# A change to a kernel

A Trainium2 kernel in raw Bass. Each change is traced through the code before it is run; then its result is given, and at the end why.

## The inputs

From the reference program:

~~~python
kernel_name = 'mk_gnn_ffn_d4_gnn_r16_9f5d5f'
~~~

The reference program's inputs, by name, type and shape:

~~~text
x: float32 [625, 768]
src: int32 [10000]
dst: int32 [10000]
edge_type_3: int32 [10000]
node_type_3: int32 [625]
L0_gnn_t: float32 []
L0_gnn_W1: float32 [768, 1536]
L0_gnn_b1: float32 [1536]
L0_gnn_bn_gamma: float32 [1536]
L0_gnn_bn_beta: float32 [1536]
L0_gnn_bn_mean: float32 [1536]
L0_gnn_bn_var: float32 [1536]
L0_gnn_W2: float32 [1536, 768]
L0_gnn_b2: float32 [768]
L0_ffn_gate_w: float32 [8, 768]
L0_ffn_w1: float32 [8, 768, 192]
L0_ffn_b1: float32 [8, 192]
L0_ffn_w2: float32 [8, 192, 768]
L0_ffn_b2: float32 [8, 768]
L1_gnn_W1: float32 [768, 768]
L1_gnn_b1: float32 [768]
L1_gnn_W2: float32 [768, 768]
L1_gnn_b2: float32 [768]
L1_ffn_router_w: float32 [8, 768]
L1_ffn_w1: float32 [8, 128, 768]
L1_ffn_w2: float32 [8, 768, 128]
L2_gnn_W1: float32 [1024, 768]
L2_gnn_att_src1: float32 [8, 128]
L2_gnn_att_dst1: float32 [8, 128]
L2_gnn_b1: float32 [1024]
L2_gnn_W2: float32 [768, 1024]
L2_gnn_att_src2: float32 [1, 768]
L2_gnn_att_dst2: float32 [1, 768]
L2_gnn_b2: float32 [768]
L2_ffn_slot_params: float32 [768, 8, 4]
L2_ffn_scale: float32 []
L2_ffn_W_down: float32 [8, 768, 96]
L2_ffn_b_down: float32 [8, 96]
L2_ffn_W_up: float32 [8, 96, 768]
L2_ffn_b_up: float32 [8, 768]
L3_gnn_node_emb: float32 [3, 128]
L3_gnn_w_rel1: float32 [3, 896, 896]
L3_gnn_w_root1: float32 [896, 896]
L3_gnn_b1: float32 [896]
L3_gnn_w_rel2: float32 [3, 896, 768]
L3_gnn_w_root2: float32 [896, 768]
L3_gnn_b2: float32 [768]
L3_gnn_w_rel3: float32 [3, 768, 768]
L3_gnn_w_root3: float32 [768, 768]
L3_gnn_b3: float32 [768]
L3_ffn_gate_w: float32 [8, 768]
L3_ffn_w1: float32 [8, 768, 192]
L3_ffn_b1: float32 [8, 192]
L3_ffn_w2: float32 [8, 192, 768]
L3_ffn_b2: float32 [8, 768]
~~~

## The kernel

This version passes the check below. Parts that the changes do not touch are left out, as marked.

~~~python
import numpy as np
import concourse.bass as bass
import concourse.mybir as mybir
from concourse.alu_op_type import AluOpType as ALU
from contextlib import ExitStack
f32, f32r = mybir.dt.float32, mybir.dt.float32r
bf16, i16, i32, u32 = mybir.dt.bfloat16, mybir.dt.int16, mybir.dt.int32, mybir.dt.uint32
ACT = mybir.ActivationFunctionType
AX = mybir.AxisListType
P = 128
NODES, D = 625, 768
NT, TN = 5, 125
NP = NODES + 1
CH = [(0, 312), (312, 314)]
WIDE = 314
KD = D // P
EDGES = 10000
ET = EDGES // TN
HALF = NP // 2
FRACTION = 2.0 ** -12
SPAN_TILES = (28, 28, 24)
SPANS = len(SPAN_TILES)
SPAN_FIRST = tuple(sum(SPAN_TILES[:i]) for i in range(SPANS))
OFFSET = 0.4375
assert sum(SPAN_TILES) == ET and SPANS == 3 and SPAN_TILES[-1] // 4 > 5
# ... lines 26 to 31 stand in the diff
R_STAGGER = (0, 1, 3, 4, 6, 7, 9)
R_ENDS = (20, 49)
R_RANKS = len(R_BANKS)
R_DRAINS = SPANS * R_RANKS
def r_first(p, r):
    return R_ENDS[p - 1] + R_STAGGER[r] + 1 if p else 0
def r_last(p, r):
    return R_ENDS[p] + R_STAGGER[r] if p < SPANS - 1 else ET - 1
assert 3 * R_NARROW <= 512 and all((r_last(p, r) - r_first(p, r) + 1) * TN * FRACTION - OFFSET < 0.5
                                   for p in range(SPANS) for r in range(R_RANKS))
LASTS = (SPANS - 1) * 5
# ... lines 43 to 62 left out
HALF_ROWS, LATER_ROWS = 314, 312
# ... lines 64 to 96 left out
FIRST_UNIT, at = {}, 0
# ... lines 98 to 103 left out
COLS, at = {}, 0
# ... lines 105 to 116 left out
    first = [(0, 0), (0, 1), (1, 0), (1, 1)] if c == 0 else [(0, 0), (1, 0), (0, 1), (1, 1)]
# ... lines 118 to 125 left out
def plan_groups():
# ... lines 127 to 129 left out
    spare, user = list(range(8)), {}
    left = []
    def add(label, idx, sem, value, held=False, b=None):
# ... lines 133 to 141 left out
        spare.extend(where[label, i][0] for i in n)
    def turned_behind(label, sem, following, first=0, between=None):
# ... lines 144 to 164 left out
    def several(label, n, sem, first=0, per=1):
# ... lines 166 to 200 left out
    def pairs(label, first=0, n=2):
# ... lines 202 to 204 left out
    spare = [1, 2, 7, 0, 3, 4, 5, 6]
# ... lines 206 to 226 left out
    for c in range(4):
        for n, half in half_tiles(c):
# ... lines 229 to 239 left out
            if i == min(SOURCES_AT):
                spare = [b for b in spare if b not in (4, 5, 6, 7)]
            for h in SOURCES_AT.get(i, ()):
                spare.extend(SOURCE_BANKS[h % 2])
                sources("g2p", h, SOURCE_BANKS[h % 2])
                spare = [b for b in spare if b not in (4, 5, 6, 7)]
# ... lines 246 to 251 left out
    spare.extend((4, 5, 6, 7))
# ... lines 253 to 261 left out
    for c in range(2):
# ... lines 263 to 274 left out
            pairs("g2q_uvT")
            pairs("g2q_uvB", 0, 4)
# ... lines 277 to 282 stand in the diff
    several("f2_dispatch", 1, "f2_dispatch_read")
    several("f2_combineT", 2, "f2_combineT_read")
    several("f2_tilde", 2, "f2_tilde_read")
    several("f2_tildeT", 1, "f2_tildeT_read")
    several("f2_hidden", 2, "f2_hidden_read")
# ... lines 288 to 293 stand in the diff
        def types(feed, c):
            if key == "g3a":
# ... lines 296 to 329 left out
    return groups, where, {group: at for at, group in enumerate(closing)}
# ... lines 331 to 391 left out
def network(nc, x_in, edges_in, wa, wb, wc, cols_in, bias_in, rows_in, att_in, scalars_in, w_down_in,
            w_up_in, emb_in, types_in, w1_in, w2_in, heads_in, out):
    ctx = ExitStack()
    with ctx:
        sems = {}
        def S(event):
            name = FAMILY.get(event, (event, 0))[0]
            if name not in sems:
                sems[name] = ctx.enter_context(nc.semaphore(name))
            return sems[name]
        def E(event, count):
            return S(event), count + FAMILY.get(event, (event, 0))[1]
# ... lines 404 to 406 left out
        top = [start]
        def up32(n):
            return -(-n // 32) * 32
        def region(nbytes):
            off = top[0]
# ... lines 412 to 415 left out
        def at_(name, shape, dt, off):
            return nc.alloc_sbuf_tensor_at(name, shape, dt, offset=off)
# ... lines 418 to 420 left out
        XT = region(2 * up32(K1 * NP * 4) + 64)
        HT = region(2 * 12 * NP * 4)
        NM = region(2 * NT * D1 * 4 + 64)
# ... lines 424 to 429 left out
        xn = at_("xn", [TN, NT, D], f32, HT)
# ... lines 431 to 436 left out
        acc = at_("acc", [TN, NT, D1], f32, HT)
        rel = at_("rel", [TN, RELS, NT, NP], f32r, HT + 17920)
        OH = HT + 17920 + up32(RELS * NT * NP * 4)
        assert OH <= NM
        OSLOTS = 4
        src_hot = at_("src_hot", [P, OSLOTS, NODES], bf16, XT)
        dst_hot = at_("dst_hot", [P, OSLOTS, WIDE], bf16, XT + up32(OSLOTS * NODES * 2))
# ... lines 444 to 446 left out
        h1 = at_("h1", [TN, NT, HEADS, HD], f32, NM)
        mask_off = NM + NT * HEADS * HD * 4
        maskT = at_("maskT", [TN, NT, 2 * HALF_ROWS], bf16, mask_off)
        gat_small = mask_off + up32(NT * 2 * HALF_ROWS * 2)
        h2_hi = at_("h2_hi", [TN, NT, 2 + D], f32r, NM)
        h2_lo = [at_(f"h2_lo{c}", [TN, NT, 386 - 2 * c], f32r, NM + 15424 + c * 7744) for c in range(2)]
        prob = [at_(f"prob{i}", [TN, NT, NP], f32, XT + i * up32(NT * NP * 4)) for i in range(2)]
        uB = [at_(f"uB{i}", [TN, 2, NP], f32, XT + 2 * up32(NT * NP * 4) + i * up32(2 * NP * 4)) for i in range(2)]
        prob_early = [at_(f"prob_early{i}", [TN, NT, NP], f32, (ht_lo_off, HT)[i] + 7488) for i in range(2)]
        uB_early = [at_(f"uB_early{i}", [TN, 2, NP], f32, (ht_lo_off, HT)[i]) for i in range(2)]
# ... lines 457 to 460 left out
        last_lo = at_("last_lo", [TN, NT, NP], f32r, XT)
        last_hi = at_("last_hi", [TN, NT, NP], f32r, XT + up32(NT * NP * 4))
        folded_1 = at_("folded_1", [P, KD, 64], f32r, xt_lo_off + 15360)
        folded_2 = at_("folded_2", [P, HEADS, 64], f32r, HT + 8 * NP * 4 + 7520)
        w1_first = at_("w1_first", [P, 6, D], f32, XT + 15360)
        w2_rows = at_("w2_rows", [P, HEADS, D], f32, HT + 15360)
        att_2 = at_("att_2", [P, 2, D], f32, HT + 39936)
        fold_junk = at_("fold_junk", [P, 2, D], f32, HT + 46080)
        lesser = at_("lesser", [TN, 3, NP], f32, HT + 8 * NP * 4)
        w_down = at_("w_down", [P, EXPERTS, KD, SLOT_H], f32, HT + 15360)
        w_up = at_("w_up", [P, KD, D], f32, HT + 15360 + 18432)
        own_slots = at_("own_slots", [P, KD, SLOTS], f32, NM + 34688)
# ... lines 473 to 478 stand in the diff
        bias = at_("bias", [P, D1], f32, bias_off)
        bias8 = at_("bias8", [P, D], f32, bias_off)
        TSLOTS = 6
        tmp_off = region(TSLOTS * WIDE * 4)
        tmp = at_("tmp", [P, TSLOTS, WIDE], f32, tmp_off)
        iota = new("iota", [TN, NP], i16)
# ... lines 485 to 487 left out
        nm_at = [NM]
        def nm_new(name, shape, dt):
            off = nm_at[0]
            nm_at[0] += up32(int(np.prod(shape[1:])) * 4)
            return at_(name, shape, dt, off)
# ... lines 493 to 499 left out
        assert nm_at[0] <= NM + 20480
# ... lines 501 to 503 left out
        e_int = at_("e_int", [P, 3, ET], i32, NM)
        edge = new("edge", [TN, 3, ET])
        small = new("small", [P, SMALL])
        sp_tmp = at_("sp_tmp", [P, KD, SLOTS], f32, tmp_off)
        sp_hi = at_("sp_hi", [P, KD, SLOTS], f32r, tmp_off + 5984)
        sp_lo = at_("sp_lo", [P, KD, SLOTS], f32r, tmp_off + 6752)
        used_small = [0]
        def sm(n):
            a = used_small[0]
            used_small[0] += n
            assert used_small[0] <= SMALL
# ... lines 515 to 525 left out
        sel8 = sm(SLOTS)
        a_cols, a_src5, a_max = sm(NT * 16), sm(NT * 8), sm(NT * 8)
        no_edge, slot_sum, unoffset = sm(NT), sm(KD * 4), sm(1)
# ... lines 529 to 535 stand in the diff
        through_lo = [at_(f"through_lo{c}", [TN, NT, chunk], f32r, NM + 9024 + 8960 * (1 + c)) for c in range(2)]
        types_K = at_("types_K", [P, NP], f32r, xt_lo_off + up32(KD * NP * 4))
        type_rows = [at_(f"type_rows{i}", [P, chunk], f32r, (HT + 57344, XT + up32(KD * NP * 4))[i]) for i in range(2)]
        rows_K = at_("rows_K", [P, NP], f32r, gat_small)
        uvT = [at_(f"uvT{i}", [P, NP], f32r, gat_small + (i + 1) * up32(NP * 4)) for i in range(2)]
        assert gat_small + 3 * up32(NP * 4) <= NM + 2 * NT * D1 * 4
        sel = at_("sel", [P, HEADS, P], f32r, ht_lo_off + 8 * NP * 4)
        uv = [at_(f"uv{i}", [TN, NT, 40], f32r, ht_lo_off + 8 * NP * 4 + 4096 + i * 800) for i in range(2)]
        w1_last = at_("w1_last", [P, 2, D], f32, tmp_off)
        att_1 = at_("att_1", [P, HEADS, 2 * HEADS], f32, tmp_off + 6144)
        fold_T = at_("fold_T", [2 * HEADS, D], f32, HT + 52224)
        mean = at_("mean", [TN, 2, NT, HEAD_DIM], f32, tmp_off)
        lead = KD * NP - KD * NP // 8 * 8
        edge_scores = [at_(f"edge_scores{i}", [TN, lead + 2 * HALF_ROWS], f32, (xt_lo_off, XT)[i] + (KD * NP - lead) * 4)
                       [:, lead:].rearrange("p (t c) -> p t c", t=2) for i in range(2)]
        head_T = at_("head_T", [P, NODES], f32, ht_lo_off + 8 * NP * 4 + 4096 + 1632)
        e_full = [at_(f"e_full{i}", [TN, D], f32, HT + 46080 + i * 3072) for i in range(2)]
        logits = at_("logits", [TN, NT, D], f32, HT + 15360)
        f2s = [NM]
# ... lines 555 to 561 stand in the diff
        dispatch = f2_new("dispatch", [TN, NT, SLOTS])
        logitsT = f2_new("logitsT", [SLOTS, NP])
        combine_K = f2_new("combine_K", [3 * SLOTS, NP], f32r)
        tilde, tildeT = f2_new("tilde", [SLOTS, D]), f2_new("tildeT", [P, KD, SLOTS])
        slot_hidden, hidden_T = f2_new("slot_hidden", [SLOTS, D]), f2_new("hidden_T", [P, KD, SLOTS])
# ... lines 567 to 579 stand in the diff
        rounded = at_("rounded", [TN, NT, HALF], f32, tmp_off)
        assert NT * HALF * 4 <= TSLOTS * WIDE * 4
        parts_off = XT + up32(OSLOTS * (NODES + 2 * HALF) * 2) + 704
        fraction_parts = at_("fraction_parts", [TN, NT, HALF], f32, up32(parts_off))
        assert up32(parts_off) + NT * HALF * 4 <= xt_lo_off
        fraction_sums = at_("fraction_sums", [TN, NT, HALF], f32, HT + 52224)
        dst_place = at_("dst_place", [TN, ET], f32, XT + up32(OSLOTS * (NODES + 2 * HALF) * 2) + 64)
        dst_adds = at_("dst_adds", [TN, ET], f32, XT + up32(OSLOTS * (NODES + 2 * HALF) * 2) + 64 + 320)
# ... lines 588 to 591 left out
        def bank(label, i):
            return banks[WHERE[label, i][0]]
        def r_view(buffer, d):
            s0, s1, wide = R_BANKS[d % R_RANKS]
            if wide:
                return buffer[0:TN, 0:R_WIDE]
            return buffer[0:TN, 0:(s1 - s0) * R_NARROW].rearrange("p (s n) -> p s n", n=R_NARROW)
# ... lines 599 to 604 stand in the diff
        def await_group(engine, label, i):
            engine.wait_ge(*E("group_closed", CLOSED[label, i] + 1))
        def f(ap):
# ... lines 608 to 652 left out
        def _(pool):
            pool.iota(iota[:], pattern=[[1, NP]], base=0, channel_multiplier=0).then_inc(S("consts"), 1)
            pool.iota(idx8[:, 0:8].bitcast(i32), pattern=[[1, 8]], base=0, channel_multiplier=0).then_inc(S("consts"), 1)
            pool.iota(idx8[:, 8:9].bitcast(i32), pattern=[[0, 1]], base=0, channel_multiplier=1).then_inc(S("consts"), 1)
# ... lines 657 to 702 left out
            n_shared = sum(len(units) for units in ROUNDED_AT.values())
            after = shared + n_shared
            ring_units(pool, UP_UNITS["g0"], shared - UP_UNITS["g0"], split(UNIT))
            for i, u in enumerate(range(shared, after)):
# ... lines 707 to 719 left out
            for base, step in ((0, 1), (SLOT_H - 1, -1)):
                pool.wait_ge(*E("consts", made))
                made += 1
                pool.affine_select(out=own_slots[:].rearrange("p j (e s) -> p j e s", s=4),
                                   in_=own_slots[:].rearrange("p j (e s) -> p j e s", s=4), compare_op=ALU.is_ge,
# ... lines 725 to 730 stand in the diff
        def _(act):
            def fill_bias(name, row, width):
# ... lines 733 to 789 left out
            def second_half(label, target, tiles=range(NT)):
                for s in tiles:
                    act.wait_ge(*E(label + "_fraction", LASTS - NT + s + 1))
                    act.activation(target[:, s, HALF:NP], fraction_sums[:, s], ACT.Identity,
                                   bias=unfraction[0:TN], scale=-1 / FRACTION).then_inc(S(label + "_counts_ready"), 1)
# ... lines 795 to 1001 left out
            def head_out(h):
# ... lines 1003 to 1009 left out
                act.activation(hT_hi[:, h, 0:NODES], head_T[:], ACT.Copy).then_inc(S("g2p_high"), 1)
# ... lines 1011 to 1041 left out
            def unit_rows(n):
# ... lines 1043 to 1047 left out
                act.activation(xn[:, n], x[0:TN, n], ACT.Identity, bias=centre[0:TN, n:n + 1],
                               scale=rstd[0:TN, n:n + 1]).then_inc(S("f2_xn"), 1)
            for n in range(NT - 1):
                unit_rows(n)
            tile_high("f2_xT", KD, 0)
            unit_rows(NT - 1)
            for n in range(1, NT):
                tile_high("f2_xT", KD, n)
            act.wait_ge(*E("slots_split", 1))
            act.dma_start(node_type_i[:], types_in.to_broadcast([P, NODES])).then_inc(S("types_loaded"), 16)
            act.dma_start(emb[:], emb_in).then_inc(S("emb_loaded"), 16)
# ... lines 1059 to 1082 left out
            def take(d):
                await_group(act, "R", d)
                if d >= R_RANKS:
                    act.wait_ge(*E("R_settled", d - R_RANKS + 1))
# ... lines 1087 to 1103 left out
            def counts_ready(i):
                act.wait_ge(*E("R_fraction", i - 2 * R_RANKS + 1))
                act.activation(r_target(rel[:, 1], i), r_target(r_fraction, i), ACT.Identity, bias=unfraction[0:TN],
                               scale=-1 / FRACTION).then_inc(S("R_counts_ready"), 1)
# ... lines 1108 to 1156 left out
        def _(dve):
            done = [0]
            def link(ins):
                done[0] += 1
                ins.then_inc(S("dve_step"), 1)
                dve.wait_ge(*E("dve_step", done[0]))
            TT, TS, STT = dve.tensor_tensor, dve.tensor_scalar, dve.scalar_tensor_tensor
# ... lines 1164 to 1222 left out
            def clear_pad(name):
                dve.memset(f(xT_hi[:, :, NODES:NP]), 0.0).then_inc(S(name), 1)
                dve.memset(f(xT_lo[:, :, NODES:NP]), 0.0).then_inc(S(name), 1)
# ... lines 1226 to 1238 left out
            def split_destinations():
                link(TS(dst_adds[:], edge[:, 1], float(HALF), None, ALU.is_ge))
                TS(dst_place[:], dst_adds[:], -float(HALF), None, ALU.mult).then_inc(S("dst_split"), 1)
                dve.wait_ge(*E("dst_split", 1))
                TT(dst_place[:], dst_place[:], edge[:, 1], ALU.add).then_inc(S("dst_split"), 1)
                TS(dst_adds[:], dst_adds[:], FRACTION - 1.0, 1.0, ALU.mult, ALU.add).then_inc(S("dst_split"), 1)
# ... lines 1245 to 1248 left out
            def one_hots(label, source, target, during):
                def hot(label, source, t, k):
                    TS(src_hot[0:TN, k], iota[:, 0:NODES], source[:, t:t + 1], None, ALU.is_equal
                       ).then_inc(S(label + "_hot"), 1)
                    TS(dst_hot[0:TN, k], iota[:, 0:HALF + 1], dst_place[:, t:t + 1], dst_adds[:, t:t + 1],
                       ALU.is_equal, ALU.mult).then_inc(S(label + "_hot"), 1)
# ... lines 1255 to 1368 left out
            def route(s):
# ... lines 1370 to 1423 left out
                if s != "f1":
                    dve.wait_ge(*E(s + "_rows_split", 1))
                    TS(bias8_signed[:], f(bias8_parts[:]), sign, None, ALU.mult).then_inc(S(s + "_rows_split"), 1)
# ... lines 1427 to 1429 left out
            def select_rows(s):
                target = select_last if s == "f3" else select
                link(dve.memset(f(target[:]), 0.0))
                for q in range(4):
                    rows = slice(32 * q, 32 * q + 4)
                    dve.tensor_copy(target[rows, 3 * q:3 * q + 3], f(pat[rows])).then_inc(S(s + "_select"), 1)
            def clear_before(s, event, count):
                dve.wait_ge(*E(event, count))
                dve.memset(cpad[:], 0.0).then_inc(S(s + "_cpad_clear"), 1)
                dve.memset(f(cT[:, NODES:NP]), 0.0).then_inc(S(s + "_cT_pad"), 1)
# ... lines 1440 to 1473 left out
            dve.memset(unfraction, SPANS * OFFSET / FRACTION).then_inc(S("offset_row"), 1)
# ... lines 1475 to 1487 left out
            def messages(span, q):
                if (span, q) == (0, 2):
# ... lines 1490 to 1492 left out
                    TS(stats[0:TN, NT:2 * NT], stats[0:TN, 0:NT], -1.0 / D, None, ALU.mult).then_inc(S("g0_mean"), 1)
# ... lines 1494 to 1496 left out
                    TS(bn_s, col("bn_var"), 1e-5, None, ALU.add).then_inc(S("bn_var"), 1)
# ... lines 1498 to 1542 left out
            await_group(dve, "A", SPANS * NT - 1)
            dve.wait_ge(*E("g0_num_low", NT))
            dve.memset(xT_full[:, :, NODES:NP], 0.0).then_inc(S("g0_xT_pad"), 1)
            for j in range(2 * KD + 2):
                if j < 2 * KD:
                    cn = CH[j // KD][1]
                    T, R = tmp[:, j % 3, 0:cn], tmp[:, 3 + j % 2, 0:cn]
                    dve.wait_ge(*E("g0_den_read", j + 1))
                    link(dve.reciprocal(R, R))
                    if j == 0:
                        fractions_end("A")
                        dve.memset(f(xT_hi[:, :, NODES:NP]), 0.0).then_inc(S("g0_xT_pad"), 1)
                        dve.wait_ge(*E("g0_xT_pad", 2))
                    await_group(dve, "g0_num", j)
                    TT(T, bank("g0_num", j)[:, 0:cn], R, ALU.mult).then_inc(S("g0_num_read"), 1)
                if 1 <= j <= 2 * KD:
                    i = j - 1
                    (c0, cn), ft = CH[i // KD], i % KD
                    T = tmp[:, i % 3, 0:cn]
# ... lines 1562 to 1610 left out
            for i in range(2 * NT + 1):
# ... lines 1612 to 1620 left out
                if i >= 1:
# ... lines 1622 to 1624 left out
                    TT(nm_lo[:, n, at], xn[:, n, at], f(nm_hi[:, n, at]), ALU.subtract).then_inc(S("g1b_nodes_low"), 1)
# ... lines 1626 to 1634 left out
            def edge_mask():
                for i in range(2 * NT):
# ... lines 1637 to 1643 left out
                    TS(maskT[:, d, later + a * TN + lead:later + b * TN], bank("g2_maskT", i)[0:TN, lead:(b - a) * TN],
                       0.0, FAR, ALU.is_equal, ALU.mult).then_inc(S("g2_masked"), 1)
# ... lines 1646 to 1670 left out
            def score_columns(layer):
# ... lines 1672 to 1678 left out
                TS(v8(a_src5), scores[:, :, 0], 0.2, None, ALU.mult).then_inc(S(layer + "_fifth"), 1)
            def shift_parts(layer, half, heads):
                four = slice(4 * half, 4 * half + 4)
                most, target = v8(a_max)[:, :, four], scores[:, :, 1, four]
# ... lines 1683 to 1732 left out
            def head_mean(h):
# ... lines 1734 to 1739 left out
                for i, (a, b) in enumerate(parts):
                    await_group(dve, "g2p_agg", 2 * h + i)
                    TS(total[:, a:b], sums(i)[:, :, HEAD_DIM], 1e-16, None, ALU.add).then_inc(S("g2p_sum"), 1)
# ... lines 1743 to 1750 left out
            def head_low(h):
                dve.wait_ge(*E("g2p_high", h + 1))
                TT(hT_lo[:, h, 0:NODES], head_T[:], f(hT_hi[:, h, 0:NODES]), ALU.subtract).then_inc(S("g2p_low"), 1)
            for h in range(HEADS + 3):
# ... lines 1755 to 1758 left out
                if h == 3:
                    for half in (hT_hi, hT_lo):
                        dve.memset(f(half[:, 0:HEADS, NODES:NP]), 0.0).then_inc(S("hT_pads"), 1)
# ... lines 1762 to 1775 left out
            def slot_parts():
                dve.wait_ge(*E("slots_norm", 1))
                link(TS(slot_sum, slot_sum, 1e-6, None, ALU.add))
# ... lines 1779 to 1783 left out
                link(TS(sp_tmp[:], sp_tmp[:], slot_scale, None, ALU.mult))
# ... lines 1785 to 1790 left out
            def second_low(c):
# ... lines 1792 to 1795 left out
                    dve.wait_ge(*E("g2q_uvB_read", 4))
                for n in range(NT):
# ... lines 1798 to 1804 stand in the diff
            for i in range(2 * NT):
                n, c = i % NT, i // NT
                at, total = slice(c * 384, (c + 1) * 384), sum8[0:TN, n:n + 1]
                await_group(dve, "g2q_agg", i)
                if c == 0:
                    link(TS(total, bank("g2q_agg", i)[0:TN, 0:1], 1e-16, None, ALU.add))
                    link(dve.reciprocal(total, total))
                STT(x[0:TN, n, at], bank("g2q_agg", i)[0:TN, 2 - 2 * c:386 - 2 * c], total, x[0:TN, n, at],
                    ALU.mult, ALU.add).then_inc(S("g2_x"), 1)
# ... lines 1814 to 1821 stand in the diff
                dve.wait_ge(*E("f2_std", n + 1))
                r = rstd[0:TN, n:n + 1]
# ... lines 1824 to 1830 left out
            for c, (c0, cn) in enumerate(CH):
# ... lines 1832 to 1835 left out
            dve.tensor_reduce(row_peak[:], logitsT[:, 0:NODES], AX.X, ALU.max, negate=True
# ... lines 1837 to 1854 left out
            for i, (a, b) in enumerate(((0, 4), (4, NT))):
                dve.wait_ge(*E("f2_combine_high", 2 * i + 2))
# ... lines 1857 to 1862 stand in the diff
                TS(tilde[:, c * 384:(c + 1) * 384], bank("f2_tilde", c)[0:SLOTS, 0:384], row_sum[:], None, ALU.mult
                   ).then_inc(S("f2_tilde_read"), 1)
# ... lines 1865 to 1886 stand in the diff
            TS(types_K[:, 0:NODES], node_type_i[:], rel_index[0:P], None, ALU.is_equal).then_inc(S("types_hot"), 1)
            dve.wait_ge(*E("emb_loaded", 16))
            link(dve.tensor_copy(emb_parts[:, 0], emb[:]))
            TT(emb_parts[:, 1], emb[:], f(emb_parts[:, 0]), ALU.subtract).then_inc(S("emb_split"), 1)
# ... lines 1891 to 1900 left out
            for c in range(2):
                dve.wait_ge(*E("f2_up_high", 2 * c + 2))
                at = slice(c * 384, (c + 1) * 384)
                TT(slot_out_K[SLOTS:2 * SLOTS, at], bank("f2_up", c)[0:SLOTS, 0:384], f(slot_out_K[0:SLOTS, at]),
                   ALU.subtract).then_inc(S("f2_up_read"), 1)
            for i in range(2 * NT):
                n, at = i % NT, slice(i // NT * 384, (i // NT + 1) * 384)
                await_group(dve, "f2_down", i)
                TT(x[0:TN, n, at], bank("f2_down", i)[0:TN, 0:384], x[0:TN, n, at], ALU.add).then_inc(S("f2_x"), 1)
            def settle_relations(d):
                taken, rounded_ = r_view(r_taken[:, d % R_RANKS], d), r_view(r_rounded[:, d % 3], d)
                whole, fraction = r_target(rel[:, 0], d), r_target(r_fraction, d)
                dve.wait_ge(*E("R_rounded", d + 1))
                if d < R_RANKS:
# ... lines 1915 to 1917 left out
                dve.wait_ge(*E("R_parts", d - R_RANKS + 1))
                dve.wait_ge(*E("R_settled", d - R_RANKS + 1))
                ins = TT(fraction, fraction, taken, ALU.add)
                if d >= 2 * R_RANKS:
                    ins.then_inc(S("R_fraction"), 1)
                else:
# ... lines 1924 to 1932 stand in the diff
                    link(last)
                    for n in range(NT):
                        last = dve.bn_aggr(moments[0:TN, 2 * n:2 * n + 2], stats[0:TN, 12 * n:12 * n + 12])
                elif i == 2 * NT + 1:
                    link(last)
                    TS(rstd[0:TN], moments[0:TN].rearrange("p (n k) -> p n k", k=2)[:, :, 1], LN_EPS, None, ALU.add
                       ).then_inc(S("g3_var"), 1)
                elif i == 2 * NT + 2:
                    dve.wait_ge(*E("g3_std", 1))
                    link(dve.reciprocal(rstd[0:TN], rstd[0:TN]))
                for n in range(NT):
                    if i == 2 * NT + 3 + n:
                        TS(acc[:, n, 0:D], x[0:TN, n], moments[0:TN, 2 * n:2 * n + 1], rstd[0:TN, n:n + 1],
                           ALU.subtract, ALU.mult).then_inc(S("g3_xn"), 1)
                for d in range(R_DRAINS - R_RANKS):
                    if t == r_last(d // R_RANKS, d % R_RANKS) + R_SLOTS + 1:
                        settle_relations(d)
            def turned_parts(key, k, n):
                at = slice(n * TN, (n + 1) * TN)
                for i, (a, b) in ((2 * n, (0, 4)), (2 * n + 1, (4, k))):
                    dve.wait_ge(*E(key + "_hT_high", i + 1))
                    rows = bank(key + "_hT", i)[:, 0:(b - a) * TN].rearrange("p (k n) -> p k n", n=TN)
                    if key == "g3a":
                        ins = TT(xT_lo[:, a:b, at], rows, f(xT_hi[:, a:b, at]), ALU.subtract)
                    else:
                        ins = STT(xT_lo[:, a:b, at], rows, 0.0, f(xT_hi[:, a:b, at]), ALU.max, ALU.subtract)
                    ins.then_inc(S(key + "_hT_low"), 1)
# ... lines 1960 to 1963 left out
            def settle_last(first, last):
                for d in range(R_DRAINS - R_RANKS + first, R_DRAINS - R_RANKS + last):
                    settle_relations(d)
            def other_relations():
                dve.wait_ge(*E("R_settled", R_DRAINS))
                dve.wait_ge(*E("R_counts_ready", R_RANKS))
# ... lines 1970 to 2018 left out
            await_group(dve, "R", R_DRAINS - 1)
# ... lines 2020 to 2056 left out
        def _(pe):
            def open_bank(label, i):
                b, user = WHERE[label, i]
                if user:
                    pe.wait_ge(*E(*user))
                return banks[b]
            closed = [0]
            def close(ins, label, i):
                assert CLOSED[label, i] == closed[0], (label, i)
                closed[0] += 1
                ins.then_inc(S("group_closed"), 1)
            past = [False]
            def tell_used(ins):
                if past[0]:
                    ins.then_inc(S("unit_used"), 1)
# ... lines 2072 to 2076 left out
            def turn_tile(label, src, k, n):
                for i, (a, b) in ((2 * n, (0, 4)), (2 * n + 1, (4, k))):
                    dst = open_bank(label, i)
                    for j in range(a, b):
                        last = pe.transpose(dst[:, (j - a) * TN:(j - a + 1) * TN], src[:, n, j * P:(j + 1) * P],
                                            ident[0:TN, 0:TN])
                    close(last, label, i)
            def transposes(label, src, k, ready, before=0):
                for n in range(NT):
                    pe.wait_ge(*E(ready, before + n + 1))
                    turn_tile(label, src, k, n)
# ... lines 2088 to 2164 left out
            def count_edges(label, before_last=None):
                def step(span, t, k, first=False, last_tile=False):
                    pe.wait_ge(*E(label + "_hot", t * 2 + (2 + 2 * SPAN_FIRST[span])))
                    rows = slice(0, TN + 1 if first else TN)
                    for s in range(NT):
                        if first:
                            open_bank(label, span * NT + s)
                        ins = pe.matmul(bank(label, span * NT + s)[0:TN, 0:HALF + 1],
# ... lines 2173 to 2176 left out
                    if not last_tile:
                        ins.then_inc(S(label + "_hot_used"), 1)
# ... lines 2179 to 2453 left out
            def last_scores(c, k):
                if (c, k) == LAST_TURN:
                    turn_head(HEADS - 1)
                elif (c, k) == LAST_ROWS:
# ... lines 2458 to 2461 left out
                elif (c, k) == LAST_SOURCES:
# ... lines 2463 to 2466 left out
                elif (c, k) == LAST_SHIFTS:
                    shift_rows("g2q", 0)
                elif (c, k) == LAST_SHIFT:
# ... lines 2470 to 2473 left out
            for i in range(2 * NT):
                n, c = i % NT, i // NT
                at = slice(386 * c, 386 + 384 * c)
                if i == NT:
                    pe.wait_ge(*E("g2_h2", 2 * NT))
                dst = open_bank("g2q_agg", i)
                to = slice(n * TN, (n + 1) * TN)
                for s in range(NT):
                    if i == 0:
                        pe.wait_ge(*E("g2q_prob", s + 1))
# ... lines 2484 to 2490 stand in the diff
                pe.wait_ge(*E("f2_xT_low", (6, 2 * NT)[c]))
                dst = open_bank("f2_logitsT", c)
                for k in range(KD):
# ... lines 2494 to 2511 stand in the diff
                for n in range(a, b):
                    last = pe.transpose(dst[0:SLOTS, (n - a) * TN:(n - a + 1) * TN], combine[:, n], ident[0:TN, 0:TN])
                close(last, "f2_combineT", i)
            pe.wait_ge(*E("f2_dispatch_read", 1))
            for c in range(2):
                dst = open_bank("f2_tilde", c)
                for n in range(NT):
                    last = pe.matmul(dst[0:SLOTS, 0:384], dispatch[:, n], xn[:, n, c * 384:(c + 1) * 384],
                                     start=n == 0, stop=n == NT - 1)
                close(last, "f2_tilde", c)
            def slots_turned(label, src, ready):
                dst = open_bank(label, 0)
                for j in range(KD):
                    if j in (0, KD // 2):
                        pe.wait_ge(*E(ready, 1 if j == 0 else 2))
                    last = pe.transpose(dst[:, j * SLOTS:(j + 1) * SLOTS], src[:, j * P:(j + 1) * P],
# ... lines 2528 to 2533 stand in the diff
                dst = open_bank("f2_hidden", c)
                for k in range(KD):
                    last = pe.matmul(dst[0:SLOTS, 0:384].rearrange("p (e h) -> p e h", h=SLOT_H), tildeT[:, k],
                                     w_down[:, 4 * c:4 * c + 4, k], start=k == 0, stop=k == KD - 1)
                close(last, "f2_hidden", c)
# ... lines 2539 to 2541 left out
            for c in range(2):
                seeded.append(open_bank("f2_up", c))
# ... lines 2544 to 2546 left out
            for c, dst in enumerate(seeded):
                at = slice(c * 384, (c + 1) * 384)
# ... lines 2549 to 2554 stand in the diff
                for n in range(NT):
# ... lines 2556 to 2581 stand in the diff
                head = kt if tile_ready is None else HEAD_UNITS * per
                own = range(1 if typed else 0, kt)
                order = [(j, n) for n in range(NT) for j in own if j < head] if tile_ready else []
# ... lines 2585 to 2587 left out
                def weights(j):
                    u, pos = divmod(relation_chunk(key, feed, c) * kt + j, per)
                    return u + FIRST_UNIT["d", key], pos, slice(pos * cw, (pos + 1) * cw)
                if typed:
# ... lines 2592 to 2595 left out
                    dst = open_bank("g3a_types", at)
                    close(three(dst[0:4, 0:cw], emb_parts[:, 0], emb_parts[:, 1], w_hi[:, u % RING, w], w_lo[:, u % RING, w],
# ... lines 2598 to 2600 left out
                for j, n in order:
                    u, pos, w = weights(j)
                    k, i, at = j - own[0], first + n, slice(n * TN, (n + 1) * TN)
                    if pos == 0 and n == 0:
                        pe.wait_ge(*E("unit_split", u + 1))
                    if k == 0:
                        if tile_ready:
                            tile_ready(n)
                        open_bank(label, i)
                    last = three(bank(label, i)[0:TN, 0:cw], xT_hi[:, k, at], xT_lo[:, k, at], w_hi[:, u % RING, w],
                                 w_lo[:, u % RING, w], k == 0, j == kt - 1 and not typed)
                    used = pos == per - 1 and n == NT - 1
                    if used and (typed or j < kt - 1):
# ... lines 2614 to 2659 left out
            for key, following in (("g3a", "g3b"), ("g3b", "g3c"), ("g3c", "f3")):
# ... lines 2661 to 2663 left out
                for step, r, c in RELATION_STEPS:
# ... lines 2665 to 2667 left out
                    if key == "g3a" and (r, c) == (0, 0):
                        pe.wait_ge(*E("R_settled", R_DRAINS))
                        pe.wait_ge(*E("R_counts_ready", R_RANKS))
# ... lines 2671 to 2760 left out
~~~

## The check

Each version is built for the chip and then run in the instruction-level simulator with its race detector on. The run must end, and the outputs must be finite and agree with the reference within bounds. A version can fail by a data race, a semaphore race, a deadlock, NaN or inf, wrong values, a read of memory that it has not written, or a refusal by the build. The simulator fills memory that was never written with NaN and refuses most reads of bytes that still belong to an earlier tile.

## Change 1, to the kernel above

~~~diff
--- before.py
+++ after.py
@@ -26,6 +26,7 @@
 assert max(SPAN_TILES) * TN < 4096 and max(SPAN_TILES) * TN * FRACTION - OFFSET < 0.5
 ROUNDER = 1.5 * 2.0 ** 23
 R_SLOTS = 8
+R_EARLY_RANKS = 4
 R_WIDE = 456
 R_NARROW = NP - R_WIDE
 R_BANKS = ((0, 1, True), (0, 3, False), (1, 2, True), (2, 3, True), (3, 4, True), (3, 5, False), (4, 5, True))
@@ -277,6 +278,7 @@
         closing.extend(ends)
         give_back("g2b", range(c * NT, (c + 1) * NT))
     several("g2q_agg", 2 * NT, "g2_x")
+    spare, counting = spare[:-R_EARLY_RANKS], spare[-R_EARLY_RANKS:]
     several("f2_xT", 2 * NT, "f2_xT_low")
     several("f2_logitsT", 2, "f2_logitsT_read")
     several("f2_logits", 1, "f2_logits_read")
@@ -288,6 +290,7 @@
     several("f2_hiddenT", 1, "f2_hiddenT_read")
     several("f2_up", 2, "f2_up_read")
     several("f2_down", 2 * NT, "f2_x")
+    spare = counting + spare
     several("R", R_DRAINS, "R_taken")
     several("g3a_hT", 2 * NT, "g3a_hT_low")
     for key, following in (("g3a", "g3b_hT"), ("g3b", "g3c_hT"), ("g3c", "f3_xT")):
@@ -473,6 +476,7 @@
         ADJ = top[0]
         adj = new("adj", [TN, NT, NP], f32r)
         raw = new("raw", [P, RING, UNIT_WIDE])
+        split_off = top[0]
         w_hi = new("w_hi", [P, RING, UNIT_WIDE], f32r)
         w_lo = new("w_lo", [P, RING, UNIT_WIDE], f32r)
         bias_off = region(D1 * 4)
@@ -529,7 +533,7 @@
         a_part = sm(NT * 4)
         rstd_1, spread = a_part[:, 0:NT], a_part[:, NT:2 * NT]
         idx8 = new("idx8", [P, NT * 8], u32)
-        emb = at_("emb", [P, 4], f32, tmp_off + 3200)
+        emb = at_("emb", [P, 4], f32, HT + 54752)
         emb_parts = new("emb_parts", [P, 2, 4], f32r)
         chunk = DOWN["g3a"][1]
         through_hi = [at_(f"through_hi{c}", [TN, NT, chunk + 2 - 2 * c], f32r, NM + c * 9024) for c in range(2)]
@@ -555,7 +559,7 @@
         def f2_new(name, shape, dt=f32):
             off = f2s[0]
             f2s[0] += up32(int(np.prod(shape[1:])) * 4)
-            assert f2s[0] <= NM + 34688
+            assert f2s[0] <= gat_small + 2 * up32(NP * 4)
             return at_(name, shape, dt, off)
         slot_logits = f2_new("slot_logits", [TN, NT, SLOTS])
         combine = f2_new("combine", [TN, NT, SLOTS])
@@ -567,13 +571,16 @@
         slot_out_K = f2_new("slot_out_K", [3 * SLOTS, D], f32r)
         col_peak, col_sum = f2_new("col_peak", [TN, NT]), f2_new("col_sum", [TN, NT])
         row_peak, row_sum = f2_new("row_peak", [SLOTS, 1]), f2_new("row_sum", [SLOTS, 1])
-        node_type_i = at_("node_type_i", [P, NODES], i32, tmp_off)
+        node_type_i = at_("node_type_i", [P, NODES], i32, HT + 52224)
         r_src = at_("r_src", [P, R_SLOTS, NODES], bf16, XT)
         r_dst = at_("r_dst", [P, R_SLOTS, NP], bf16, XT + up32(R_SLOTS * NODES * 2))
         r_fraction = at_("r_fraction", [TN, 2 + NT * NP], f32, HT + 17920 + NT * NP * 4 - 8)[:, 2:].rearrange(
             "p (n k) -> p n k", n=NT)
-        r_value = at_("r_value", [TN, 2, ET], f32, XT + 24000)
-        r_zeros = at_("r_zeros", [P, 3 * R_NARROW], bf16, XT + up32(R_SLOTS * NODES * 2) + up32(R_SLOTS * NP * 2))
+        r_value = at_("r_value", [TN, 2, ET], f32, HT + 58432)
+        early_off = [gat_small + 2 * up32(NP * 4)] + [tmp_off + 768 + i * 2560 for i in range(2)] + [split_off + i * 2560 for i in range(5)]
+        early = [at_(f"early{t}", [P, NP + NODES], bf16, off) for t, off in enumerate(early_off)]
+        r_zeros = at_("r_zeros", [P, 3 * R_NARROW], bf16, HT + 59072)
+        assert len(early_off) == R_SLOTS and 768 + 2 * 2560 <= 5984
         r_taken = at_("r_taken", [TN, R_RANKS, 512], f32, HT + 42976)
         r_rounded = at_("r_rounded", [TN, 3, 512], f32, tmp_off)
         assert 42976 + R_RANKS * 2048 <= 2 * 12 * NP * 4 and 3 * 2048 <= TSLOTS * WIDE * 4
@@ -599,6 +606,10 @@
         def r_target(counts, d):
             s0, s1, wide = R_BANKS[d % R_RANKS]
             return counts[:, s0, 0:R_WIDE] if wide else counts[:, s0:s1, R_WIDE:NP]
+        def r_hots(t):
+            if t < R_SLOTS:
+                return early[t][0:TN, NP:NP + NODES], early[t][0:TN, 0:NP]
+            return r_src[0:TN, t % R_SLOTS], r_dst[0:TN, t % R_SLOTS]
         def col(name, i=None):
             a, b = COLS[name]
             return cols[:, a:b] if i is None else cols[:, a + i:a + i + 1]
@@ -725,6 +736,7 @@
                                    fill=0.0, base=base, pattern=[[step * P, KD], [-step * SLOT_H, EXPERTS], [0, 4]],
                                    channel_multiplier=step).then_inc(S("consts"), 1)
             pool.wait_ge(*E("f2_x", 2 * NT))
+            pool.wait_ge(*E("R_hot_used", R_SLOTS))
             ring_units(pool, UNITS_A, UNITS_B, split(UNIT_WIDE, n_shared))
             ring_units(pool, UNITS_A + UNITS_B, UNITS_C, split(UNIT, n_shared))
         @block.scalar
@@ -1798,7 +1810,23 @@
                     dve.wait_ge(*E("g2_h2_high", c * NT + n + 1))
                     TT(h2_lo[c][:, n, 2 - 2 * c:386 - 2 * c], bank("g2b", c * NT + n)[0:TN, 0:384],
                        f(h2_hi[:, n, 2 + c * 384:2 + (c + 1) * 384]), ALU.subtract).then_inc(S("g2_h2"), 1)
+            TS(r_value[:, 0], edge[:, 2], 0.0, None, ALU.is_equal)
+            link(TS(r_value[:, 1], edge[:, 2], 1.0, FRACTION, ALU.is_equal, ALU.mult))
+            link(TT(r_value[:, 0], r_value[:, 0], r_value[:, 1], ALU.add))
+            def relation_hot(t):
+                source, target = r_hots(t)
+                if t >= 2 * R_SLOTS:
+                    used, ended = t - R_SLOTS, [r_last(p, R_RANKS - 1) for p in range(SPANS)]
+                    if used in ended:
+                        await_group(dve, "R", R_RANKS * ended.index(used) + R_RANKS - 1)
+                    else:
+                        dve.wait_ge(*E("R_hot_used", used + 1 - sum(e < used for e in ended)))
+                TS(source, iota[:, 0:NODES], edge[:, 0, t:t + 1], None, ALU.is_equal).then_inc(S("R_hot"), 1)
+                TS(target, iota[:, 0:NP], edge[:, 1, t:t + 1], r_value[:, 0, t:t + 1], ALU.is_equal, ALU.mult
+                   ).then_inc(S("R_hot"), 1)
             second_low(0)
+            for t in range(3):
+                relation_hot(t)
             weights_of_last()
             second_low(1)
             slot_squares()
@@ -1814,8 +1842,13 @@
                 dve.wait_ge(*E("g2_x", i + 1))
                 if c == 0:
                     node_stats(n, 0)
-                    if n == 1:
+                    if n == 0:
+                        dve.memset(r_zeros[:], 0.0).then_inc(S("R_zeros"), 1)
+                        relation_hot(3)
+                    elif n == 1:
                         slot_parts()
+                    elif n < 4:
+                        relation_hot(n + 2)
                     continue
                 measure("f2", n)
                 dve.wait_ge(*E("f2_aggregated", n + 1))
@@ -1857,6 +1890,8 @@
                 at = slice(a * TN, b * TN)
                 TT(combine_K[2 * SLOTS:3 * SLOTS, at], bank("f2_combineT", i)[0:SLOTS, 0:(b - a) * TN],
                    f(combine_K[0:SLOTS, at]), ALU.subtract).then_inc(S("f2_combineT_read"), 1)
+            relation_hot(6)
+            relation_hot(7)
             dve.wait_ge(*E("f2_row_total", 1))
             for c in range(2):
                 await_group(dve, "f2_tilde", c)
@@ -1865,22 +1900,7 @@
             await_group(dve, "f2_tildeT", 0)
             dve.tensor_copy(tildeT[:].rearrange("p k s -> p (k s)"), bank("f2_tildeT", 0)[:, 0:KD * SLOTS]
                             ).then_inc(S("f2_tildeT_read"), 1)
-            TS(r_value[:, 0], edge[:, 2], 0.0, None, ALU.is_equal)
-            link(TS(r_value[:, 1], edge[:, 2], 1.0, FRACTION, ALU.is_equal, ALU.mult))
-            link(TT(r_value[:, 0], r_value[:, 0], r_value[:, 1], ALU.add))
-            def relation_hot(t):
-                k = t % R_SLOTS
-                if t >= R_SLOTS:
-                    used, ended = t - R_SLOTS, [r_last(p, R_RANKS - 1) for p in range(SPANS)]
-                    if used in ended:
-                        await_group(dve, "R", R_RANKS * ended.index(used) + R_RANKS - 1)
-                    else:
-                        dve.wait_ge(*E("R_hot_used", used + 1 - sum(e < used for e in ended)))
-                TS(r_src[0:TN, k], iota[:, 0:NODES], edge[:, 0, t:t + 1], None, ALU.is_equal).then_inc(S("R_hot"), 1)
-                TS(r_dst[0:TN, k], iota[:, 0:NP], edge[:, 1, t:t + 1], r_value[:, 0, t:t + 1], ALU.is_equal, ALU.mult
-                   ).then_inc(S("R_hot"), 1)
-            dve.memset(r_zeros[:], 0.0).then_inc(S("R_zeros"), 1)
-            for t in range(R_SLOTS):
+            for t in range(R_SLOTS, 2 * R_SLOTS):
                 relation_hot(t)
             dve.wait_ge(*E("types_loaded", 16))
             link(TS(rel_index[32:64], rel_index[32:64], -32.0, None, ALU.add))
@@ -1924,9 +1944,9 @@
                     dve.wait_ge(*E("R_whole", d - R_RANKS + 1))
                 STT(whole, rounded_, -ROUNDER, f(whole), ALU.add, ALU.add).then_inc(S("R_settled"), 1)
             dve.wait_ge(*E("f2_x", 2 * NT))
-            for t in range(R_SLOTS, ET):
+            for t in range(2 * R_SLOTS, ET):
                 relation_hot(t)
-                i = t - R_SLOTS
+                i = t - 2 * R_SLOTS
                 if i < 2 * NT:
                     last = node_stats(i // 2, i % 2)
                 elif i == 2 * NT:
@@ -2484,7 +2504,38 @@
                     last = three(dst[0:TN, 0:386 - 2 * c], last_hi[:, s, to], last_lo[:, s, to], h2_hi[:, s, at],
                                  h2_lo[c][:, s], s == 0, s == NT - 1)
                 close(last, "g2q_agg", i)
-            transposes("f2_xT", xn, KD, "f2_xn")
+            def count_relations(t, first, last):
+                source, target = r_hots(t)
+                pe.wait_ge(*E("R_hot", 2 * t + 2))
+                for r in range(first, last):
+                    s0, s1, wide = R_BANKS[r]
+                    p = next(p for p in range(SPANS) if t <= r_last(p, r))
+                    d, at, cn = R_RANKS * p + r, *((slice(0, R_WIDE), R_WIDE) if wide else (slice(R_WIDE, NP), R_NARROW))
+                    if t == r_first(p, r):
+                        open_bank("R", d)
+                        if not wide:
+                            pe.wait_ge(*E("R_zeros", 1))
+                            pe.matmul(bank("R", d)[0:TN, 0:(s1 - s0) * cn], source[:, 0:TN],
+                                      r_zeros[0:TN, 0:(s1 - s0) * cn], start=True, stop=False)
+                    for c, s in enumerate(range(s0, s1)):
+                        ins = pe.matmul(bank("R", d)[0:TN, c * cn:(c + 1) * cn], source[:, s * TN:(s + 1) * TN],
+                                        target[:, at], start=t == r_first(p, r) and wide,
+                                        stop=t == r_last(p, r) and s == s1 - 1)
+                    if t == r_last(p, r):
+                        close(ins, "R", d)
+                    elif r == R_RANKS - 1:
+                        ins.then_inc(S("R_hot_used"), 1)
+            def turn_rows(n):
+                pe.wait_ge(*E("f2_xn", n + 1))
+                turn_tile("f2_xT", xn, KD, n)
+            turn_rows(0)
+            turn_rows(1)
+            count_relations(0, 0, R_EARLY_RANKS)
+            turn_rows(2)
+            count_relations(1, 0, R_EARLY_RANKS)
+            turn_rows(3)
+            count_relations(2, 0, R_EARLY_RANKS)
+            turn_rows(4)
             pe.wait_ge(*E("slots_split", 1))
             pe.wait_ge(*E("f2_xT_pad", 2))
             for c, (c0, cn) in enumerate(CH):
@@ -2494,18 +2545,21 @@
                     last = three(dst[0:SLOTS, 0:cn], sp_hi[:, k], sp_lo[:, k], xT_hi[:, k, c0:c0 + cn],
                                  xT_lo[:, k, c0:c0 + cn], k == 0, k == KD - 1)
                 close(last, "f2_logitsT", c)
+            count_relations(3, 0, R_EARLY_RANKS)
             pe.wait_ge(*E("f2_logitsT_read", 2))
             dst = open_bank("f2_logits", 0)
             for n in range(NT):
                 last = pe.transpose(dst[0:TN, n * SLOTS:(n + 1) * SLOTS], logitsT[:, n * TN:(n + 1) * TN],
                                     ident[0:SLOTS, 0:SLOTS])
             close(last, "f2_logits", 0)
+            count_relations(4, 0, R_EARLY_RANKS)
             pe.wait_ge(*E("f2_column_exp", 1))
             dst = open_bank("f2_dispatch", 0)
             for n in range(NT):
                 last = pe.transpose(dst[0:TN, n * SLOTS:(n + 1) * SLOTS], logitsT[:, n * TN:(n + 1) * TN],
                                     ident[0:SLOTS, 0:SLOTS])
             close(last, "f2_dispatch", 0)
+            count_relations(5, 0, R_EARLY_RANKS)
             pe.wait_ge(*E("f2_combine", 1))
             for i, (a, b) in enumerate(((0, 4), (4, NT))):
                 dst = open_bank("f2_combineT", i)
@@ -2528,6 +2582,7 @@
                                         ident[0:SLOTS, 0:SLOTS])
                 close(last, label, 0)
             slots_turned("f2_tildeT", tilde, "f2_tilde_read")
+            count_relations(6, 0, R_EARLY_RANKS)
             pe.wait_ge(*E("slot_weights", 16 * (EXPERTS + 1)))
             pe.wait_ge(*E("f2_tildeT_read", 1))
             for c in range(2):
@@ -2549,6 +2604,7 @@
                 for j in range(KD):
                     last = pe.matmul(dst[0:SLOTS, 0:384], hidden_T[:, j], w_up[:, j, at], start=False, stop=j == KD - 1)
                 close(last, "f2_up", c)
+            count_relations(7, 0, R_EARLY_RANKS)
             pe.wait_ge(*E("f2_combineT_read", 2))
             for c in range(2):
                 pe.wait_ge(*E("f2_up_read", c + 1))
@@ -2556,26 +2612,10 @@
                     dst = open_bank("f2_down", c * NT + n)
                     close(pe.matmul(dst[0:TN, 0:384], combine_K[:, n * TN:(n + 1) * TN],
                                     slot_out_K[:, c * 384:(c + 1) * 384], start=True, stop=True), "f2_down", c * NT + n)
-            pe.wait_ge(*E("R_zeros", 1))
-            for t in range(ET):
-                k = t % R_SLOTS
-                pe.wait_ge(*E("R_hot", 2 * t + 2))
-                for r, (s0, s1, wide) in enumerate(R_BANKS):
-                    p = next(p for p in range(SPANS) if t <= r_last(p, r))
-                    d, at, cn = R_RANKS * p + r, *((slice(0, R_WIDE), R_WIDE) if wide else (slice(R_WIDE, NP), R_NARROW))
-                    if t == r_first(p, r):
-                        open_bank("R", d)
-                        if not wide:
-                            pe.matmul(bank("R", d)[0:TN, 0:(s1 - s0) * cn], r_src[0:TN, k, 0:TN],
-                                      r_zeros[0:TN, 0:(s1 - s0) * cn], start=True, stop=False)
-                    for c, s in enumerate(range(s0, s1)):
-                        last = pe.matmul(bank("R", d)[0:TN, c * cn:(c + 1) * cn], r_src[0:TN, k, s * TN:(s + 1) * TN],
-                                         r_dst[0:TN, k, at], start=t == r_first(p, r) and wide,
-                                         stop=t == r_last(p, r) and s == s1 - 1)
-                    if t == r_last(p, r):
-                        close(last, "R", d)
-                    elif r == R_RANKS - 1:
-                        last.then_inc(S("R_hot_used"), 1)
+            for t in range(R_SLOTS):
+                count_relations(t, R_EARLY_RANKS, R_RANKS)
+            for t in range(R_SLOTS, ET):
+                count_relations(t, 0, R_RANKS)
             def through(key, label, feed, c, first, tile_ready=None, turn=None, after=None):
                 kt, cw, chunks, per = DOWN[key]
                 typed = key == "g3a"
~~~

### Trace

1. Hunks in order.
- `R_EARLY_RANKS = 4`.
- `plan_groups` holds four banks in `counting` from `g2q_agg` to `f2_down`, then hands them to `R` first.
- `split_off` names the start of `w_hi`.
- `emb` goes to HT+54752.
- The f2 limit falls to `gat_small + 2 * up32(NP * 4)`.
- `node_type_i` goes to HT+52224, `r_value` to HT+58432, `r_zeros` to HT+59072. Eight `early` tiles are added in NM, `tmp`, `w_hi` and `w_lo`.
- `r_hots(t)` selects the tile.
- Pool waits for `R_hot_used` 8.
- DVE makes hots 0 to 7 among the g2/f2 work, 8 to 15 after `f2_tildeT`, and the rest from 16.
- PE counts ranks 0 to 3 of tiles 0 to 7 between f2 stages, then ranks 4 to 6, then tiles 8 to 79.

2. Sizes. `up32(2504)` is 2528. One early tile is (626+625)*2 = 2502 bytes, under both 2528 and the 2560 step. The source view starts at byte 1252, a multiple of 2, so the element alignment the Trainium skill asks for holds. The narrow zero operand is 3*170*2 = 1020 bytes, so `r_zeros` ends at HT+60092, and HT holds 2*12*626*4 = 60096. `r_value` takes 640 bytes and ends at 59072, exactly where `r_zeros` starts.

3. Does `early[0]` collide with `h2_lo[1]`, which `second_low(1)` writes after `relation_hot(0)`? `h2_lo[1]` is NM+23168 plus 5*384*4 = 7680, ending at 30848. `gat_small` is NM + NT*HEADS*HD*4 + 6304. The offset 39936 of `att_2` after `w2_rows` at 15360 gives HEADS = 8. `w1_first` and `w1_last` hold 8 blocks of 128 rows, so the head width is 128 and HD is at least that. Thus `gat_small` is at least NM+26784, and `early[0]` starts at NM+31840 or above. No overlap. With HD = 130 it would end at 34662, still under `own_slots` at 34688.

4. `early[0]` has the address of `uvT[1]`. Could that still be read? The visible g2q call is `shift_rows("g2q", 0)`, and the last layer has a single head (`att_2` is `[P, 2, D]`), so the second half appears to belong to g2p. DVE has read g2b banks in `second_low(0)` before `relation_hot(0)`, and those groups close after every g2p head on PE. The Trainium skill's TensorE page says matmuls complete in program order. The actual `uvT` indexing is left out; the printed lines point to safety.

5. The f2 tiles under the lower limit, in bytes: 640*3 + 2528*2 + 3072 + 768 + 3072 + 768 + 3072 + 4*32 = 17856. The limit is above 31000, so the assertion holds.

6. `early[1]` and `early[2]` lie at `tmp_off` +768 to +3270 and +3328 to +5830. `sp_tmp` ends at 768 (6*32*4) and `sp_hi` starts at 5984, so they fit between. `mean` is an older g2p tile; its results feed hT and so precede the g2b groups DVE has already awaited. `node_type_i` and `emb` have moved away. `r_rounded` overwrites this area only after `take(d)` has passed `await_group(act, "R", d)`, whose first close is at t = 20; PE reads tiles 0 to 7 before that.

7. `early[3]` to `early[7]` occupy 12742 bytes from `w_hi`. The first write, `relation_hot(3)`, comes at i = 0 of the `g2q_agg` loop, after `second_low(1)` has consumed all g2b banks, so earlier weight reads are complete. The next weight splits are pool's units from `UNITS_A` on. Do they overwrite early tiles? Pool now waits for `R_hot_used` 8. The increments come at `r == R_RANKS - 1`, which only the second pass reaches, one per tile: 8 after tile 7. None of tiles 0 to 7 is an end tile (29 is the first), so no increment is missing. PE needs no new weights before that point, so this wait closes no cycle.

8. The moved HT tiles. `w_up` ends at 15360+18432+18432 = 52224, where `node_type_i` begins; that ends at 54724, before `emb`. If `ht_lo_off` is HT+30048, these overlap `sel` (50080 to 54176) and `uv[0]` (54176 to 54976). ACT's DMAs follow `slots_split`, which DVE raises at i = 1 after `g2q_agg` closes; the scores that used `sel` and `uv` precede that. `head_T` ends at 58308, below `r_value`. `r_taken` spans 42976 to 57312 and overlays `node_type_i` and `emb`. Its slots 4 and 5 are first written after rank 4 closes at t = 26; that close needs `R_hot` 54, which DVE issues after reading types and embeddings. Ordered.

9. `type_rows[0]` at HT+57344 is 448*4 = 1792 bytes, reaching 59136, over `r_value` and the head of `r_zeros`. It belongs to g3a, after every count: PE waits for `R_hot` 160 at t = 79 before any `g3a_types` matmul. Closed.

10. PE banks. The four `R` groups keep their own banks while f2 rotates over the other four. The second f2 turn waits for tile 0's low part; ACT does `tile_high("f2_xT", KD, 0)` after `unit_rows(3)`, with no need of later turns. `count_relations(0)` may need `g2_x` up to 10. Can DVE reach i = 9? It needs `g2q_agg` 9, already issued by PE, plus statistics and ACT's square roots. ACT reaches `unit_rows(4)` needing only tile 0 turned, which is `turn_rows(0)`, before the count. No cycle. Later: `tildeT` reuses a `combineT` bank, whose read precedes the `tilde` reads on DVE; `up` reuses `tildeT` and `hidden` banks, both read earlier.

11. `R_hot` values. `count_relations(2)` needs 6, given before the `g2q_agg` loop. Tile 3 needs 8 at n = 0; tiles 4 and 5 come at n = 2 and 3, before logits. Tiles 6 and 7 come before the `f2_tilde` reads, and PE asks for them after `tildeT` and after `f2_up`. `R_zeros` is set at i = 0 and awaited for each narrow open. No count is awaited ahead of a DVE instruction that depends on it.

12. Accumulation. For r = 1 and r = 5 a zero matmul with `start=True` covers 510 columns, then adds follow. For wide ranks t = 0 starts. Per the Trainium skill's PSUM page, a start clears only its own bank and quadrants, and f2 groups run in other banks. Every (t, rank) pair is counted once. Early R parts close nothing, so the `CLOSED` order is kept.

13. Slot reuse: t = 8 to 15 write `r_src` and `r_dst` for the first time, after the logits matmuls that read XT, as `f2_tildeT` is awaited. t = 16 waits for `R_hot_used` 9, tile 8 done. Settling stays at `r_last + 9`, at most 67, and `g3_xn` ends at i = 17, t = 33.

14. `FAMILY` offsets and the bodies of `several`, `weights_of_last` and `slot_squares` are left out; no printed line shows a clash. The riskiest new access is pool's refill of `w_hi` over early tiles, closed by `pool.wait_ge(*E("R_hot_used", R_SLOTS))`. No fault was found; the forecast is a pass.

Verdict before the run: it passes the check (chance of passing: 80 in 100).

### Result

The version passed the check. It also gave the right result on a Trainium2 chip.

## Why change 1 passed

A near version failed with a data race:

~~~text
RaceCondition: Single-core race (core 0)
READ(r_zeros_174) without proper synchronization with prior op WRITE(w_lo_96) which is Pool instruction #225, but this READ is only synchronized with Pool instructions through #221.
Prior Instruction I-608 :  PL TensorTensor wait:S[unit_high]>=R[Pool_tmp_605] out=[dt.float32r@w_lo_96_set:[[2688, 128], [1, 896]]] in=[dt.float32@raw_94_set:[[2688, 128], [1, 896]], dt.float32@w_hi_95_set:[[2688, 128], [1, 896]]] op=AluOpType.subtract  update:S[unit_split]++1
[cut]
~~~

From that version to this one:

~~~diff
--- before.py
+++ after.py
@@ -580,5 +580,5 @@
         early_off = [gat_small + 2 * up32(NP * 4)] + [tmp_off + 768 + i * 2560 for i in range(2)] + [split_off + i * 2560 for i in range(5)]
         early = [at_(f"early{t}", [P, NP + NODES], bf16, off) for t, off in enumerate(early_off)]
-        r_zeros = at_("r_zeros", [P, 3 * R_NARROW], bf16, split_off + 5 * 2560)
+        r_zeros = at_("r_zeros", [P, 3 * R_NARROW], bf16, HT + 59072)
         assert len(early_off) == R_SLOTS and 768 + 2 * 2560 <= 5984
         r_taken = at_("r_taken", [TN, R_RANKS, 512], f32, HT + 42976)
~~~

The place most easily broken is the lifetime of `r_zeros`. It is not an early tile that dies after tile 7: `if t == r_first(p, r)` with `not wide` reads it again whenever ranks 1 and 5 reopen, at tiles 22 and 28, then 51 and 57. Of the relation counts, the pool engine waits only for `R_hot_used` 8, beside `f2_x`, and then refills the weight ring.

The near version put `r_zeros` at `split_off + 5 * 2560`, bytes 12800 to 13820. The message gives a ring row of 2688 floats, 10752 bytes, so `w_lo` slot 0 of 896 floats spans 10752 to 14336 and contains those bytes. Its racing pair is that pool subtract into `w_lo` and a READ of `r_zeros`; the reader is likely PE's zero matmul at a later reopening, not named in the message.

The line `r_zeros = at_("r_zeros", [P, 3 * R_NARROW], bf16, HT + 59072)` takes it out of the ring. It ends at 60092 of HT's 60096 bytes, above `r_taken`'s end at 57312. `type_rows[0]`, reaching 59136, belongs to g3a, after all counts. The five early tiles may stay in the ring, because `pool.wait_ge(*E("R_hot_used", R_SLOTS))` covers their last read. The deciding rule, that every reader must finish before the bytes are rewritten, comes from the code and the message.

The trace in hindsight. The outcome was forecast correctly. Steps 2 and 9 close the placement of `r_zeros`, and step 7 closes the early tiles in the ring. No step computed that `r_zeros` is read until tile 57, so step 14 ranked only the early tiles as the riskiest access.

Step 12 is false: it says "for r = 1 and r = 5 a zero matmul with `start=True` covers 510 columns". Rank 1 covers 3 * 170 = 510; rank 5, `(3, 5, False)`, covers 2 * 170 = 340. The accumulation conclusion is unaffected.

Step 10 is also false where it says "The second f2 turn waits for tile 0's low part". Each turn takes two banks, so on its own four-bank rotation `turn_rows(2)`, the third turn, is the first to reuse tile 0's banks. Its finding of no cycle is unaffected.

Step 4 rested on left-out `uvT` indexing. Step 10 assumed the left-out body of `several` rotates over four banks. Step 6 left out `w1_last` and `att_1` as earlier users of `tmp_off`. The pass shows no clash in these on the simulated run.

To carry over. When scratch is moved into a ring that another engine refills, list every later read of each moved tile, including reads on reopening a group, and check that the refill's wait covers the last one; a wait sized for the short-lived tiles does not cover a constant beside them.
